# A change to a kernel

A Trainium2 kernel in raw Bass. Each change is traced through the code before it is run; then its result is given, and at the end why.

## The inputs

From the reference program:

~~~python
kernel_name = 'mk_metaformer_d1_conv_nhwc256_r4_10b186'
~~~

The reference program's inputs, by name, type and shape:

~~~text
x: float32 [32, 16, 16, 64]
L0_conv_w_q: float32 [1, 1, 64, 256]
L0_conv_w_k: float32 [1, 1, 64, 256]
L0_conv_w_v: float32 [1, 1, 64, 256]
L0_conv_w_local: float32 [3, 3, 256, 256]
L0_conv_b_local: float32 [256]
L0_conv_w_out: float32 [1, 1, 256, 64]
L0_conv_b_out: float32 [64]
L0_ffn_Wg: float32 [64, 8]
L0_ffn_bg: float32 [8]
L0_ffn_W1: float32 [8, 64, 256]
L0_ffn_b1: float32 [8, 256]
L0_ffn_W2: float32 [8, 256, 64]
L0_ffn_b2: float32 [8, 64]
~~~

## The kernel

This version passes the check below. Parts that the changes do not touch are left out, as marked.

~~~python
import numpy as np
import concourse.bass as bass
from concourse import mybir
from contextlib import ExitStack
F32 = mybir.dt.float32
F16 = mybir.dt.float16
U32 = mybir.dt.uint32
ACT = mybir.ActivationFunctionType
ALU = mybir.AluOpType
AX = mybir.AxisListType
B, HI, WI, C = 32, 16, 16, 64
HEADS, DK, WSZ = 8, 32, 8
HC = HEADS * DK
E, HID = 8, 256
P = 128
WT = WSZ * WSZ
NT = B * HI * WI // P
TG = 4
NG = NT // TG
GT = TG * P
IG = GT // (HI * WI)
PAIRS = HEADS // 2
EP = E // 2
TAPS = 9
PADW = WI + 2
CH = E * HID // P
EPS_C, EPS_T = 1e-6, 1e-5
SCALE = DK ** -0.5
XS = 16.0
WS = 16.0
def at(g, per, extra):
    i, off = g
    static = off * per + extra
    return static if i is None else i * (2 * per) + static
def sh(g, d):
    return (g[0], g[1] + d)
def real(g):
    return g[0] is not None or 0 <= g[1] < NG
def is_step(g, s):
    return g[0] is None and g[1] == s
def tile(g, u):
    return sh(g, u // TG), u % TG
def idx(g, per, extra=0):
    return at(g, per, extra)
def wait(eng, sem, value):
    if isinstance(value, int) and value <= 0:
        return
    eng.wait_ge(sem, value)
def steps(eng, body, first, last):
    for s in range(first, 4):
        body((None, s))
    with eng.Fori(2, NG // 2 - 1) as i:
        body((i, 0))
        body((i, 1))
    for s in range(NG - 2, last + 1):
        body((None, s))
def expert(c):
    return 2 * (c // 4) + c % 2, (c % 4) // 2
N2 = NT - 4 * TG
TP = (TAPS + 1) // 2
QT = NT // 4
GATE = 21
def program(nc, x, w_q, w_k, w_v, w_local, b_local, w_out, b_out, wg, bg, w1, b1, w2, b2, out):
    ctx = ExitStack()
    with ctx:
        def sb(name, shape, dt=F32):
            return ctx.enter_context(nc.sbuf_tensor(name, shape, dt))
        def sem(name):
            return ctx.enter_context(nc.semaphore(name))
        ident = sb("ident", [P, P])
        ident16 = sb("ident16", [P, P], F16)
        iota8 = sb("iota8", [P, E])
        sel = sb("sel", [2 * E, EP, P], F16)
        wq_sb = sb("wq_sb", [C, HC])
        wk_sb = sb("wk_sb", [C, HC])
# ... lines 76 to 89 left out
        g32 = sb("g32", [P, HEADS * C])
        g_hi = sb("g_hi", [P, HEADS * C], F16)
        g_lo = sb("g_lo", [P, HEADS * C], F16)
        cv32 = sb("cv32", [C, TAPS * C])
        cv = sb("cv", [P, TAPS, 2, C], F16)
        wvo = sb("wvo", [P, PAIRS, C])
        w1_sb = sb("w1_sb", [P, E * HID])
        w1_hi = sb("w1_hi", [P, E * HID], F16)
        w1_lo = sb("w1_lo", [P, E * HID], F16)
        wg_sb = sb("wg_sb", [P, E])
        wg_hl = sb("wg_hl", [P, 2, E], F16)
        w2_sb = sb("w2_sb", [P, E, 2, C])
        x_sb = sb("x_sb", [P, NT, C])
        x1 = sb("x1", [P, NT, C])
        st = sb("st", [P, NT, 6])
        mean = sb("mean", [P, NT])
        rstd = sb("rstd", [P, NT])
        va = sb("va", [P, NT])
        vb = sb("vb", [P, NT])
        vc = sb("vc", [P, NT])
        xn = sb("xn", [P, 2, TG, 2, C])
        hl = sb("hl", [P, 2, TG, 2, C], F16)
        xsp = sb("xsp", [P, 2, IG, PADW, PADW], F16)
        bd = sb("bd", [P, 2, TG * 2, 2, WT])
        bt = sb("bt", [P, 2, TG * 2, P])
        aa = sb("aa", [P, 2, PAIRS, GT])
        sc = sb("sc", [P, 2, HEADS, WT])
        pe_ = sb("pe_", [P, 2, HEADS, WT])
        pn = sb("pn", [P, 2, HEADS * WT])
        pt = sb("pt", [P, 2, PAIRS, P])
        mx = sb("mx", [P, 2, HEADS])
        sm = sb("sm", [P, 2, HEADS])
        rs = sb("rs", [P, 2, HEADS])
        zs = sb("zs", [P, 2, TG, PAIRS, P])
        ys = sb("ys", [P, 2, GT])
        tmp = sb("tmp", [P, 2, TG, C])
        xs2 = sb("xs2", [P, 2, GT], F16)
        lg = sb("lg", [P, 2, TG, E])
        top = sb("top", [P, 2, TG, 8])
        topi = sb("topi", [P, 2, TG, 8], U32)
        topf = sb("topf", [P, 2, TG, 2])
        gap = sb("gap", [P, 2, TG])
        th = sb("th", [P, 2, TG])
        w12 = sb("w12", [P, 2, TG, 2])
        oh = sb("oh", [P, 2, 2, TG, E])
        wd = sb("wd", [P, 2, TG, E])
        wdh = sb("wdh", [P, 2, TG, 2, E], F16)
        wdT = sb("wdT", [2 * E, 2, GT], F16)
        wb = zs[:].rearrange("p b t a c -> p b t (a c)")
        wl = wloc[:].rearrange("p k t o -> p k (t o)")
        hh = wl[:, 0, 0:4 * GT].rearrange("p (a b) -> p a b", a=4)
        yw = wl[:, 1, 0:EP * GT].rearrange("p (a b) -> p a b", a=EP)
        acc = sb("acc", [P, 2, GT])
        ob = sb("ob", [P, 2, TG, C])
        banks = [ctx.enter_context(nc.psum_tensor(f"bank{i}", [P, 512], F32)) for i in range(8)]
# ... lines 145 to 160 left out
        cols_done = sem("cols_done")
        cols_ready = sem("cols_ready")
        vlT_done = sem("vlT_done")
        vlT_ready = sem("vlT_ready")
        cw_done = sem("cw_done")
        cw_ready = sem("cw_ready")
        ybias_ready = sem("ybias_ready")
        cv_ready = sem("cv_ready")
        cv_in = sem("cv_in")
        gatew_ready = sem("gatew_ready")
        dself = sem("dself")
        pself = sem("pself")
        w1_ready = sem("w1_ready")
        sq_in = sem("sq_in")
        sq_done = sem("sq_done")
        zeroed = sem("zeroed")
        norm_ready = sem("norm_ready")
        x16_done = sem("x16_done")
        xt32_done = sem("xt32_done")
        xsp_ready = sem("xsp_ready")
        bd_ready = sem("bd_ready")
        a_done = sem("a_done")
        a_ready = sem("a_ready")
        bt_done = sem("bt_done")
        bt_ready = sem("bt_ready")
        dots_done = sem("dots_done")
        mx_ready = sem("mx_ready")
        sub_ready = sem("sub_ready")
        exp_ready = sem("exp_ready")
        sum_ready = sem("sum_ready")
        rs_ready = sem("rs_ready")
        pn_ready = sem("pn_ready")
        pt_done = sem("pt_done")
        pt_ready = sem("pt_ready")
        z_done = sem("z_done")
        z_ready = sem("z_ready")
        conv_done = sem("conv_done")
        att_done = sem("att_done")
        y_ready = sem("y_ready")
        yt_done = sem("yt_done")
        x1_ready = sem("x1_ready")
        half_ready = sem("half_ready")
        st_ready = sem("st_ready")
        xt2_done = sem("xt2_done")
        xs2_ready = sem("xs2_ready")
        gate_done = sem("gate_done")
        gate_step = sem("gate_step")
        tanh_ready = sem("tanh_ready")
        wt_done = sem("wt_done")
        wt_ready = sem("wt_ready")
        wb_done = sem("wb_done")
        wb_ready = sem("wb_ready")
        h_done = sem("h_done")
        gelu_ready = sem("gelu_ready")
        ffn2_done = sem("ffn2_done")
        yw_ready = sem("yw_ready")
        acc_ready = sem("acc_ready")
        f_done = sem("f_done")
# ... lines 219 to 224 left out
        dots = [banks[0], banks[1]]
        ptb, zb = banks[2], banks[3]
        attb = banks[4]
        BTA, BTB, X16, XT32, A0, A1, YT, A2, A3 = range(9)
        turn = [banks[5 + k % 3] for k in range(9)]
        a_turn = (A0, A1, A2, A3)
        hidb = [banks[i] for i in range(4)]
# ... lines 232 to 234 left out
        def half(bank):
            return bank[:, 0:256].bitcast(F16)
        @block.sync
        def _(sp):
# ... lines 239 to 260 left out
            def body(g):
                prv = sh(g, -1)
                if real(prv):
                    b = prv[1] % 2
                    wait(sp, out_ready, at(prv, 1, 1))
                    sp.dma_start(out_tiles[:, bass.ds(idx(prv, TG), TG), :], ob[:, b]).then_inc(stored[b], 16)
# ... lines 267 to 270 left out
        def _(pool):
            nc.gpsimd.memset(ident[:], 0.0).then_inc(pself, 1)
            nc.gpsimd.iota(iota8[:], [[1, E]], base=0, channel_multiplier=0,
                           allow_small_or_imprecise_dtypes=True).then_inc(idn, 1)
            pool.wait_ge(pself, 1)
            nc.gpsimd.affine_select(out=ident[:], in_=ident[:], compare_op=ALU.not_equal, fill=1.0, base=0,
# ... lines 277 to 281 left out
            def body(g):
                if is_step(g, 2):
                    pool.wait_ge(w1_ready, 2)
                    nc.gpsimd.tensor_tensor(w1_lo[:], w1_sb[:], w1_hi[:], ALU.subtract).then_inc(w1_ready, 1)
                for u in range(TG):
                    t, v = tile(g, u)
# ... lines 288 to 291 left out
                    nc.gpsimd.tensor_tensor(pn[:, v % 2, :].rearrange("p (h j) -> p h j", h=HEADS), pe_[:, v % 2],
                                            rs[:, v % 2].unsqueeze(2).broadcast_to([P, HEADS, WT]),
                                            ALU.mult).then_inc(pn_ready, 1)
            steps(pool, body, 0, NG - 1)
            def experts(g):
                if not real(g):
                    return
                b = g[1] % 2
                wait(pool, f_done, at(g, 1, -1))
                wait(pool, yw_ready, at(g, EP, 2))
                nc.gpsimd.tensor_tensor(acc[:, b], yw[:, 0], yw[:, 1], ALU.add).then_inc(acc_ready, 1)
                for p in (2, 3):
                    wait(pool, yw_ready, at(g, EP, p + 1))
                    wait(pool, acc_ready, at(g, 3, p - 1))
                    nc.gpsimd.tensor_tensor(acc[:, b], acc[:, b], yw[:, p], ALU.add).then_inc(acc_ready, 1)
            steps(pool, experts, 0, NG - 1)
        @block.scalar
        def _(act):
            act.dma_start(wo_h[:], w_out[0, 0].rearrange("(h d) o -> d h o", d=DK)).then_inc(wout_in, 16)
            act.dma_start(wo_sb[:], w_out[0, 0].rearrange("(k i) o -> i k o", i=P)).then_inc(wout_in, 16)
            act.wait_ge(wT_done, 1)
            nc.scalar.copy(wkT[:], banks[1][0:DK, :].rearrange("p (h c) -> p h c", h=HEADS)).then_inc(qk_ready, 1)
            act.wait_ge(wT_done, 2)
            nc.scalar.copy(wvTh[:], banks[2][0:DK, :].rearrange("p (h c) -> p h c", h=HEADS)).then_inc(v_ready, 1)
            nc.scalar.copy(wvT[:], banks[3][:, 0:2 * C].rearrange("p (k c) -> p k c", k=2)).then_inc(v_ready, 1)
            act.wait_ge(sq_in, 1)
            nc.scalar.sqrt(vb[:, 0:QT], va[:, 0:QT]).then_inc(sq_done, 1)
            def gate_tanh(t):
                wait(act, gate_step, at(t, GATE, 7))
                nc.scalar.activation(th[:, t[1] % 2], gap[:, t[1] % 2], ACT.Tanh, scale=0.5).then_inc(tanh_ready, 1)
            def weights_out(t):
                wait(act, wt_done, at(t, 1, 1))
                wait(act, wb_done, at(t, EP, -EP))
                nc.scalar.copy(wdT[:, t[1] % 2], half(ring[1])[0:2 * E]).then_inc(wt_ready, 1)
            def spread_out(t, p):
                wait(act, wb_done, at(t, EP, p + 1))
                wait(act, yw_ready, at(t, EP, -EP))
                nc.scalar.copy(wb[:, t[1] % 2, p], ring[p % 2][:]).then_inc(wb_ready, 1)
            first = (None, 0)
            def body(g):
                nxt = sh(g, 1)
                if is_step(g, 0):
                    for j in range(2):
                        act.wait_ge(vl_done, j + 1)
                        nc.scalar.copy(vl[:, 2 * j:2 * j + 2], banks[2 + j][:].rearrange("p (m o) -> p m o", m=2)).then_inc(vl_ready, 1)
                    act.wait_ge(vl_done, 3)
                    nc.scalar.copy(vl[0:C, TP - 1], banks[4][0:C, 0:HC]).then_inc(vl_ready, 1)
                    for j in range(2):
                        act.wait_ge(vlT_done, j + 1)
                        nc.scalar.copy(vlT[:, 2 * j:2 * j + 2], vltb[j][:].rearrange("p (m a c) -> p m a c", m=2, a=2)).then_inc(vlT_ready, 1)
                    act.wait_ge(vlT_done, 3)
                    nc.scalar.copy(vlT[:, TP - 1, :, 0:C], vltb[2][:, 0:2 * C].rearrange("p (a c) -> p a c", a=2)).then_inc(vlT_ready, 1)
                    act.wait_ge(cw_done, 1)
                    nc.scalar.mul(cv32[:, 0:8 * C], banks[4][0:C, :], WS).then_inc(cw_ready, 1)
                    act.wait_ge(cw_done, 2)
                    nc.scalar.mul(cv32[:, 8 * C:], banks[3][0:C, 0:C], WS).then_inc(cw_ready, 1)
                if is_step(g, 2):
                    act.wait_ge(sq_in, 2)
                    nc.scalar.sqrt(vb[:, QT:], va[:, QT:]).then_inc(sq_done, 1)
                if is_step(g, 2):
                    act.wait_ge(ffnw, 16 * 6)
                    nc.scalar.mul(w1_sb[:], w1_sb[:], WS).then_inc(w1_ready, 1)
                    act.wait_ge(w1_ready, 1)
                    nc.scalar.copy(w1_hi[:], w1_sb[:]).then_inc(w1_ready, 1)
                if is_step(g, NG - 1):
                    act.wait_ge(sq_in, 3)
                    nc.scalar.sqrt(vb[:, 0:N2], va[:, 0:N2]).then_inc(sq_done, 1)
                for u in range(TG):
                    if real(nxt):
                        if u == 1:
                            wait(act, x16_done, at(nxt, 1, 1))
                            wait(act, conv_done, at(nxt, 1, -1))
                            if is_step(nxt, 0):
                                act.wait_ge(zeroed, 1)
                            b = nxt[1] % 2
                            src = half(turn[X16])
                            nc.scalar.copy(xsp[:, b, :, 1:1 + HI, 1:1 + WI],
                                           src.rearrange("p (m y c) -> p m y c", m=IG, y=HI)).then_inc(xsp_ready, 1)
                        if u in (2, 3):
                            for pr in (2 * (u - 2), 2 * (u - 2) + 1):
                                wait(act, a_done, at(nxt, PAIRS, pr + 1))
                                wait(act, dots_done, at(nxt, TG, -TG))
                                src = turn[a_turn[pr]]
                                dst = aa[:, nxt[1] % 2, pr, :].rearrange("p (n ty c) -> p ty n c", n=2, c=WSZ)
                                nc.scalar.mul(dst, src[:].rearrange("p (ty n c) -> p ty n c", n=2, c=WSZ),
                                              1.0 / WS).then_inc(a_ready, 1)
                    t, v = tile(g, u)
                    if real(t):
                        wait(act, sub_ready, at(t, TG, v + 1))
                        wait(act, pn_ready, at(t, TG, v - 1))
                        wait(act, sum_ready, at(t, TG, v - 1))
                        nc.scalar.activation(pe_[:, v % 2], sc[:, v % 2], ACT.Exp,
                                             scale=SCALE / XS / XS).then_inc(exp_ready, 1)
                    t, v = tile(g, u - 2)
                    if real(t):
                        wait(act, pt_done, at(t, TG, v + 1))
                        wait(act, z_done, at(t, TG, v - 1))
                        nc.scalar.copy(pt[:, v % 2], ptb[:].rearrange("p (a b) -> p a b", a=PAIRS)).then_inc(pt_ready, 1)
                    t, v = tile(g, u - 3)
                    if real(t):
                        wait(act, z_done, at(t, TG, v + 1))
                        wait(act, att_done, at(t, 1, -1))
                        nc.scalar.copy(zs[:, t[1] % 2, v], zb[:].rearrange("p (a b) -> p a b", a=PAIRS)).then_inc(z_ready, 1)
                    if is_step(g, NG) and u == 2:
                        gate_tanh(first)
                    if is_step(g, NG) and u == 3:
                        weights_out(first)
                    prv = sh(g, -1)
                    if u == TG - 1 and real(prv):
                        wait(act, att_done, at(prv, 1, 1))
                        wait(act, yt_done, at(prv, 1, -1))
                        nc.scalar.activation(ys[:, prv[1] % 2, :], attb[:], ACT.Identity, scale=1.0 / (XS * WS), bias=ybias[:, 0:1]).then_inc(y_ready, 1)
                if is_step(g, NG):
                    for p in range(EP):
                        spread_out(first, p)
            steps(act, body, -1, NG)
            def experts(g):
                nxt = sh(g, 1)
                if is_step(g, 1):
                    act.wait_ge(sq_in, 4)
                    nc.scalar.sqrt(vb[:, N2:], va[:, N2:]).then_inc(sq_done, 1)
                for j in range(CH // 2):
                    if real(g):
                        for c in (2 * j, 2 * j + 1):
                            e, k = expert(c)
                            wait(act, h_done, at(g, CH, c + 1))
                            wait(act, ffn2_done, at(g, CH // 2, (c - 4) // 2 + 1))
                            nc.scalar.activation(hh[:, c % 4], hidb[c % 4][:], ACT.Gelu, scale=1.0 / (XS * WS),
                                                 bias=cols[:, 2 * e + k:2 * e + k + 1]).then_inc(gelu_ready, 1)
                    if j == 3 and real(nxt):
                        gate_tanh(nxt)
                    if j == 5 and real(nxt):
                        weights_out(nxt)
                    if j in (6, 7) and real(nxt):
                        spread_out(nxt, 2 * (j - 6))
                        spread_out(nxt, 2 * (j - 6) + 1)
            steps(act, experts, 0, NG - 1)
        @block.vector
        def _(dve):
            n = [0]
            def link(ins):
                n[0] += 1
                ins.then_inc(dself, 1)
                dve.wait_ge(dself, n[0])
            def rsqrt(eps, count, lo, hi, between=None):
                me, qe, mo, qo = (st[:, lo:hi, k] for k in (1, 2, 4, 5))
                m, r, a, b_, v = (t[:, lo:hi] for t in (mean, rstd, va, vb, vc))
                link(nc.vector.tensor_tensor(m, me, mo, ALU.add))
                link(nc.vector.tensor_tensor(a, me, mo, ALU.subtract))
                link(nc.vector.tensor_tensor(b_, qe, qo, ALU.add))
                link(nc.vector.tensor_scalar(m, m, 0.5, None, ALU.mult))
                link(nc.vector.tensor_tensor(a, a, a, ALU.mult))
                link(nc.vector.tensor_scalar(b_, b_, 1.0 / C, eps, ALU.mult, ALU.add))
                link(nc.vector.scalar_tensor_tensor(v, a, 0.25, b_, ALU.mult, ALU.add))
                nc.vector.tensor_copy(a, v).then_inc(sq_in, 1)
                if between:
                    between()
                dve.wait_ge(sq_done, count)
                link(nc.vector.reciprocal(r, b_))
                link(nc.vector.tensor_tensor(b_, r, r, ALU.mult))
                link(nc.vector.tensor_tensor(a, b_, v, ALU.mult))
                link(nc.vector.tensor_scalar(a, a, -0.5 * XS, 1.5 * XS, ALU.mult, ALU.add))
                link(nc.vector.tensor_tensor(r, r, a, ALU.mult))
            def statistics(q):
                dve.wait_ge(xl[q], 16)
                for v in range(q * QT, (q + 1) * QT):
                    nc.vector.bn_stats(st[:, v, :], x_sb[:, v, :]).then_inc(half_ready, 1)
            def split_g():
                dve.wait_ge(g_done, 1)
                link(nc.vector.tensor_scalar(g32[:], banks[4][:], WS, None, ALU.mult))
                link(nc.vector.tensor_copy(g_hi[:], g32[:]))
                nc.vector.tensor_tensor(g_lo[:], g32[:], g_hi[:], ALU.subtract).then_inc(g_ready, 1)
            dve.wait_ge(wT_done, 1)
            nc.vector.tensor_copy(wqT[:], banks[0][0:DK, :].rearrange("p (h c) -> p h c", h=HEADS)
# ... lines 466 to 469 left out
            def normalise(g, src, dup, hb):
# ... lines 471 to 482 left out
                nc.vector.tensor_tensor(hl[:, b, :, 1, :], xn[:, b, :, 0, :], hl[:, b, :, 0, :],
                                        ALU.subtract).then_inc(norm_ready, 1)
            def gate(t, residual_high=None):
                b = t[1] % 2
                done = [0]
                def step(ins):
                    done[0] += 1
                    ins.then_inc(gate_step, 1)
                def after():
                    wait(dve, gate_step, at(t, GATE, done[0]))
# ... lines 493 to 514 left out
                for k in range(2):
                    step(nc.vector.tensor_scalar(w12[:, b, :, k], th[:, b], (-0.5, 0.5)[k], 0.5, ALU.mult, ALU.add))
                after()
                for k in range(2):
                    step(nc.vector.tensor_tensor(oh[:, b, k], oh[:, b, k],
                                                 w12[:, b, :, k].unsqueeze(2).broadcast_to([P, TG, E]), ALU.mult))
                after()
                step(nc.vector.tensor_tensor(wd[:, b], oh[:, b, 0], oh[:, b, 1], ALU.add))
# ... lines 523 to 525 left out
                after()
                step(nc.vector.tensor_tensor(wdh[:, b, :, 1], wd[:, b], wdh[:, b, :, 0], ALU.subtract))
                assert done[0] == GATE
            def second_xs(t):
                wait(dve, xt2_done, at(t, 1, 1))
                wait(dve, h_done, at(t, CH, -CH))
                nc.vector.tensor_copy(xs2[:, t[1] % 2], half(ring[0])).then_inc(xs2_ready, 1)
            first, second = (None, 0), (None, 1)
            def body(g):
                nxt, prv2, nn = sh(g, 1), sh(g, -2), sh(g, 2)
                if is_step(g, -1):
                    dve.wait_ge(wvo_done, 1)
                    nc.vector.tensor_scalar(wvo[:], banks[0][:, 0:PAIRS * C].rearrange("p (a c) -> p a c", a=PAIRS),
                                            WS, None, ALU.mult).then_inc(wvo_ready, 1)
                if is_step(g, 0):
                    dve.wait_ge(cols_done, 1)
                    nc.vector.tensor_copy(cols[:], banks[1][:, 0:23]).then_inc(cols_ready, 1)
# ... lines 543 to 549 left out
                    dve.wait_ge(cv_ready, 1)
                    nc.vector.tensor_tensor(cv[0:C, :, 1, :], cvt, cv[0:C, :, 0, :], ALU.subtract).then_inc(cv_ready, 1)
                if is_step(g, 2):
                    dve.wait_ge(half_ready, NT + 2 * 4)
                    rsqrt(EPS_C, 2, QT, NT)
                if is_step(g, 3):
                    dve.wait_ge(ffnw, 16 * 6)
                    link(nc.vector.tensor_scalar(wg_sb[:], wg_sb[:], WS, None, ALU.mult))
                    link(nc.vector.tensor_copy(wg_hl[:, 0], wg_sb[:]))
                    nc.vector.tensor_tensor(wg_hl[:, 1], wg_sb[:], wg_hl[:, 0], ALU.subtract).then_inc(gatew_ready, 1)
                    dve.wait_ge(idn, 3)
                    nc.vector.tensor_tensor(
                        sel[:].rearrange("k p (e c) -> k (p e) c", e=2),
                        ident[0:2 * E, 0:E].unsqueeze(2).broadcast_to([2 * E, E, C]),
                        ident[0:2 * E, E:2 * E].unsqueeze(2).broadcast_to([2 * E, E, C]), ALU.add).then_inc(gatew_ready, 1)
                if is_step(g, NG - 1):
                    dve.wait_ge(st_ready, N2 // TG)
                    rsqrt(EPS_T, 3, 0, N2)
                for u in range(TG):
                    t, v = tile(g, u)
                    if real(t):
                        src = dots[v % 2][:].rearrange("p (h j) -> p h j", h=HEADS)
                        wait(dve, dots_done, at(t, TG, v + 1))
                        nc.vector.tensor_reduce(mx[:, v % 2], src, axis=AX.X, op=ALU.max).then_inc(mx_ready, 1)
                        wait(dve, mx_ready, at(t, TG, v + 1))
                        wait(dve, exp_ready, at(t, TG, v - 1))
                        nc.vector.tensor_tensor(sc[:, v % 2], src, mx[:, v % 2].unsqueeze(2).broadcast_to([P, HEADS, WT]),
                                                ALU.subtract).then_inc(sub_ready, 1)
                    t, v = tile(g, u - 1)
                    if real(t):
                        wait(dve, exp_ready, at(t, TG, v + 1))
                        nc.vector.reduce_sum(sm[:, v % 2], pe_[:, v % 2], axis=AX.X).then_inc(sum_ready, 1)
                        wait(dve, sum_ready, at(t, TG, v + 1))
                        wait(dve, pn_ready, at(t, TG, v - 1))
                        nc.vector.reciprocal(rs[:, v % 2], sm[:, v % 2]).then_inc(rs_ready, 1)
                    if u == 1 and real(nxt):
                        b = nxt[1] % 2
                        src = turn[XT32][:].rearrange("p (t y n c) -> p t y n c", t=TG, y=WSZ, n=2)
                        dst = bd[:, b].rearrange("p (t n) k (y c) -> p t y n k c", n=2, y=WSZ)
                        wait(dve, xt32_done, at(nxt, 1, 1))
                        wait(dve, dots_done, at(nxt, TG, -TG))
                        if is_step(nxt, 0):
                            dve.wait_ge(zeroed, 2)
                        for k in range(2):
                            nc.vector.tensor_copy(dst[k * C:(k + 1) * C, :, :, :, k, :], src[k * C:(k + 1) * C]).then_inc(bd_ready, 1)
                    if u == 2 and real(prv2):
                        src = turn[YT][:].rearrange("p (t k c) -> p t k c", t=TG, k=2)
                        b = prv2[1] % 2
                        wait(dve, yt_done, at(prv2, 1, 1))
                        xs = x_sb[:, bass.ds(idx(prv2, TG), TG), :]
                        xd = x1[:, bass.ds(idx(prv2, TG), TG), :]
                        nc.vector.tensor_tensor(tmp[:, b], src[:, :, 0], xs, ALU.add).then_inc(x1_ready, 1)
                        wait(dve, x1_ready, at(prv2, 2, 1))
                        nc.vector.tensor_tensor(xd, src[:, :, 1], tmp[:, b], ALU.add).then_inc(x1_ready, 1)
                        wait(dve, x1_ready, at(prv2, 2, 2))
                        for v in range(TG):
                            ins = nc.vector.bn_stats(st[:, idx(prv2, TG, v), :], x1[:, idx(prv2, TG, v), :])
                        ins.then_inc(st_ready, 1)
                    if u == 0 and real(g):
                        for k in range(2):
                            wait(dve, bt_done, at(g, 2, k + 1))
                            wait(dve, z_done, at(g, TG, -TG))
                            nc.vector.tensor_copy(bt[:, g[1] % 2, k * TG:(k + 1) * TG],
                                                  turn[BTA + k][:].rearrange("p (a b) -> p a b", a=TG)).then_inc(bt_ready, 1)
                    if is_step(g, 1) and u < 3:
                        statistics(u + 1)
                    if is_step(g, NG - 1) and u == 3:
                        normalise(first, x1, False, NT + 2 * NG)
                    if is_step(g, NG):
                        if u == 0:
                            second_xs(first)
                        if u == 1:
                            gate(first)
                        if u == 3:
                            normalise(second, x1, False, NT + 2 * NG)
                    if u == 3:
                        if real(nn):
                            wait(dve, xt32_done, at(nn, 1, -1))
                            normalise(nn, x_sb, True, QT if g[0] is None and g[1] < 1 else NT)
            steps(dve, body, -2, NG + 1)
            def experts(g):
                nxt, nn, prv = sh(g, 1), sh(g, 2), sh(g, -1)
                if is_step(g, 1):
                    dve.wait_ge(st_ready, NG)
                    rsqrt(EPS_T, 4, N2, NT)
                def pair_out(t, p):
                    wait(dve, ffn2_done, at(t, CH // 2, 2 * p + 2))
                    wait(dve, wb_ready, at(t, EP, p + 1))
                    wait(dve, acc_ready, at(t, 3, (-2, -2, -1, 0)[p]))
                    nc.vector.scalar_tensor_tensor(yw[:, p], outb[p % 2][:], cols[:, 16 + p:17 + p], wb[:, t[1] % 2, p],
                                                   ALU.add, ALU.mult).then_inc(yw_ready, 1)
                halves = ring[0][:].rearrange("p (t k c) -> p t k c", t=TG, k=2)
                def residual_high():
                    wait(dve, f_done, at(prv, 1, 1))
                    nc.vector.tensor_tensor(tmp[:, prv[1] % 2], halves[:, :, 0], x1[:, bass.ds(idx(prv, TG), TG), :],
                                            ALU.add).then_inc(o_step, 1)
                for j in range(CH // 2):
                    if j == 0:
                        if real(prv):
                            pair_out(prv, 3)
                        if real(nxt):
                            second_xs(nxt)
                    if j in (2, 4, 6) and real(g):
                        pair_out(g, j // 2 - 1)
                    if j == 3:
# ... lines 655 to 658 left out
                        if real(prv):
# ... lines 660 to 662 left out
                            nc.vector.tensor_tensor(ob[:, b], halves[:, :, 1], tmp[:, b], ALU.add).then_inc(out_ready, 1)
                    if j == 7 and real(nn):
                        wait(dve, xt2_done, at(nn, 1, -1))
                        normalise(nn, x1, False, NT + 2 * NG)
            steps(dve, experts, 0, NG)
        @block.tensor
        def _(pe):
            pe.wait_ge(wqkv_in, 48)
            pe.wait_ge(idn, 2)
            for bank, w in ((banks[0], wq_sb), (banks[1], wk_sb), (banks[2], wv_sb)):
                for h in range(HEADS):
                    last = nc.tensor.transpose(bank[0:DK, h * C:(h + 1) * C], w[:, h * DK:(h + 1) * DK], ident[0:C, 0:C])
                if w is wk_sb:
                    last.then_inc(wT_done, 1)
            for k in range(2):
                last = nc.tensor.transpose(banks[3][:, k * C:(k + 1) * C], wv_sb[:, k * P:(k + 1) * P], ident[0:C, 0:C])
            last.then_inc(wT_done, 1)
            pe.wait_ge(qk_ready, 2)
# ... lines 681 to 692 left out
            def conv_weights():
# ... lines 694 to 704 left out
                pe.wait_ge(rows_in, 16 * 5)
                nc.tensor.transpose(banks[1][:, 0:23], rows[:], ident[0:23, 0:23]).then_inc(cols_done, 1)
                pe.wait_ge(wvo_ready, 1)
                for m in range(TP):
# ... lines 709 to 730 left out
            def do_a(nxt, pr):
                b = nxt[1] % 2
                bank = turn[a_turn[pr]]
                rhs = xsp[:, b, :, 1:1 + HI, 1:1 + WI]
                for hv, wsp in enumerate((g_hi, g_lo)):
                    last = nc.tensor.matmul(bank[:], wsp[:, pr * P:(pr + 1) * P], rhs, start=(hv == 0), stop=(hv == 1))
                last.then_inc(a_done, 1)
            def second_xt(t):
                wait(pe, norm_ready, at(t, 1, NG + 1))
                wait(pe, wb_ready, at(t, EP, -1))
                for k in range(TG):
                    last = nc.tensor.transpose(half(ring[0])[:, k * P:(k + 1) * P],
                                               hl[:, t[1] % 2, k].rearrange("p a c -> p (a c)"), ident16[:])
                last.then_inc(xt2_done, 1)
            def gate_logits(t):
                wait(pe, xs2_ready, at(t, 1, 1))
                wait(pe, wb_ready, at(t, EP, 0))
                for v in range(TG):
                    last = nc.tensor.matmul(ring[1][:, v * 2 * E:(v + 1) * 2 * E], xs2[:, t[1] % 2, v * P:(v + 1) * P],
                                            wg_hl[:].rearrange("p k e -> p (k e)"), start=True, stop=True)
                last.then_inc(gate_done, 1)
            def weights_t(t):
                wait(pe, gate_step, at(t, GATE, GATE))
                for k in range(TG):
                    last = nc.tensor.transpose(half(ring[1])[0:2 * E, k * P:(k + 1) * P],
                                               wdh[:, t[1] % 2, k].rearrange("p a e -> p (a e)"), ident16[:])
                last.then_inc(wt_done, 1)
            def spread(t, p):
                wait(pe, wt_ready, at(t, 1, 1))
                if p == 0:
                    wait(pe, out_ready, at(sh(t, -2), 1, 1))
                wait(pe, wb_ready, at(t, EP, p - 1))
                nc.tensor.matmul(ring[p % 2][:], sel[:, p], wdT[:, t[1] % 2], start=True, stop=True).then_inc(wb_done, 1)
            first = (None, 0)
            def body(g):
# ... lines 766 to 768 left out
                if is_step(g, NG):
                    pe.wait_ge(gatew_ready, 2)
                    pe.wait_ge(bt_ready, 2 * NG)
                for u in range(TG):
                    t, v = tile(g, u)
                    if real(t):
                        b = t[1] % 2
                        if v == 0:
                            wait(pe, a_ready, at(t, PAIRS, PAIRS))
                            wait(pe, bd_ready, at(t, 2, 2))
                        wait(pe, sub_ready, at(t, TG, v - 1))
# ... lines 780 to 787 left out
                    if u == 0 and real(g):
                        for k in range(2):
                            if k == 0 and real(sh(g, -3)):
                                wait(pe, x1_ready, at(sh(g, -3), 2, 2))
                            if k == 1:
                                wait(pe, a_ready, at(g, PAIRS, 3))
                            for a in range(TG):
                                last = nc.tensor.transpose(turn[BTA + k][:, a * P:(a + 1) * P],
                                                           bd[:, g[1] % 2, k * TG + a].rearrange("p a j -> p (a j)"), ident[:])
                            last.then_inc(bt_done, 1)
                    if u == 1:
                        if real(prv):
# ... lines 800 to 809 left out
                        if real(nxt):
                            wait(pe, norm_ready, at(nxt, 1, 1))
                            wait(pe, a_ready, at(nxt, PAIRS, 0))
                            for k in range(TG):
                                last = nc.tensor.transpose(half(turn[X16])[:, k * P:(k + 1) * P],
                                                           hl[:, nb, k].rearrange("p a c -> p (a c)"), ident16[:])
                            last.then_inc(x16_done, 1)
                            wait(pe, bt_ready, at(nxt, 2, -1))
                            for k in range(TG):
                                last = nc.tensor.transpose(turn[XT32][:, k * P:(k + 1) * P],
                                                           xn[:, nb, k].rearrange("p a c -> p (a c)"), ident[:])
                            last.then_inc(xt32_done, 1)
                    if u == 2:
                        if real(nxt):
                            if is_step(nxt, 0):
                                pe.wait_ge(g_ready, 1)
                            wait(pe, xsp_ready, at(nxt, 1, 1))
                            wait(pe, bt_ready, at(nxt, 2, 0))
                            do_a(nxt, 0)
                            do_a(nxt, 1)
                        if real(prv2):
                            if real(nxt):
                                wait(pe, bd_ready, at(nxt, 2, 2))
                            else:
                                wait(pe, bt_ready, 2 * NG)
                                wait(pe, x1_ready, at(prv2, 2, 0))
                            wait(pe, y_ready, at(prv2, 1, 1))
                            for k in range(TG):
                                last = nc.tensor.transpose(turn[YT][:, k * P:(k + 1) * P], ys[:, prv2[1] % 2, k * P:(k + 1) * P], ident[:])
                            last.then_inc(yt_done, 1)
                    if u == 0 and is_step(g, NG):
                        second_xt(first)
                    if u == 3:
                        if is_step(g, NG):
                            weights_t(first)
                        if real(nxt):
                            wait(pe, a_ready, at(nxt, PAIRS, 1))
                            do_a(nxt, 2)
                            wait(pe, a_ready, at(nxt, PAIRS, 2))
                            do_a(nxt, 3)
                        if real(prv):
                            wait(pe, z_ready, at(prv, TG, TG))
                            for k in range(2):
                                for hf in range(2):
                                    pr = 2 * hf + k
                                    last = nc.tensor.matmul(attb[hf * C:(hf + 1) * C, :], wvo[:, pr], zs[:, prv[1] % 2, :, pr, :],
                                                            start=False, stop=(k == 1), skip_group_check=True)
                            last.then_inc(att_done, 1)
                        if is_step(g, NG):
                            for p in range(EP):
                                spread(first, p)
                    t, v = tile(g, u - 2)
                    if real(t):
                        wait(pe, pn_ready, at(t, TG, v + 1))
                        wait(pe, pt_ready, at(t, TG, v))
                        for pr in range(PAIRS):
                            last = nc.tensor.transpose(ptb[:, pr * P:(pr + 1) * P], pn[:, v % 2, pr * P:(pr + 1) * P], ident[:])
                        last.then_inc(pt_done, 1)
                    t, v = tile(g, u - 3)
                    if real(t):
                        wait(pe, pt_ready, at(t, TG, v + 1))
                        wait(pe, bt_ready, at(t, 2, 2))
                        wait(pe, z_ready, at(t, TG, v))
                        zo = zb[:].rearrange("p (a y n c) -> p a y n c", a=PAIRS, y=WSZ, n=2)
                        for w in range(2):
                            last = nc.tensor.matmul(zo[:, :, :, w, :], bt[:, t[1] % 2, 2 * v + w],
                                                    pt[:, v % 2, :, w * WT:(w + 1) * WT], start=True, stop=True)
                        last.then_inc(z_done, 1)
            steps(pe, body, -1, NG + 1)
            pe.wait_ge(w1_ready, 3)
            def experts(g):
                nxt, prv = sh(g, 1), sh(g, -1)
                def ffn2(t, j):
                    for c in (2 * j, 2 * j + 1):
                        e, k = expert(c)
                        hf = (e % 2) * C
                        wait(pe, gelu_ready, at(t, CH, c + 1))
                        if k == 0 and c % 2 == 0:
                            wait(pe, yw_ready, at(t, EP, c // 4 - 1))
                        last = nc.tensor.matmul(outb[(c // 4) % 2][hf:hf + C, :], w2_sb[:, e, k], hh[:, c % 4],
                                                start=(k == 0), stop=(k == 1))
                    last.then_inc(ffn2_done, 1)
                for j in range(CH // 2):
                    if real(g):
                        for c in (2 * j, 2 * j + 1):
                            e, k = expert(c)
                            if c == 0:
                                wait(pe, xs2_ready, at(g, 1, 1))
                            wait(pe, gelu_ready, at(g, CH, c - 3))
                            o = (2 * e + k) * P
                            nc.tensor.matmul(hidb[c % 4][:], w1_hi[:, o:o + P], xs2[:, g[1] % 2], start=True, stop=False)
                            nc.tensor.matmul(hidb[c % 4][:], w1_lo[:, o:o + P], xs2[:, g[1] % 2], start=False,
                                             stop=True).then_inc(h_done, 1)
                    if j == 0 and real(prv):
                        ffn2(prv, CH // 2 - 1)
                    if j > 0 and real(g):
                        ffn2(g, j - 1)
                    if j == 0 and real(nxt):
                        second_xt(nxt)
                    if j == 1 and real(nxt):
                        gate_logits(nxt)
                    if j == 3 and real(prv):
                        wait(pe, acc_ready, at(prv, 3, 3))
                        if not real(nxt):
                            wait(pe, out_ready, at(prv, 1, 0))
                            wait(pe, wb_ready, EP * NG)
                        for k in range(TG):
                            last = nc.tensor.transpose(ring[0][:, k * P:(k + 1) * P], acc[:, prv[1] % 2, k * P:(k + 1) * P], ident[:])
                        last.then_inc(f_done, 1)
                    if j == 5 and real(nxt):
                        weights_t(nxt)
                    if j in (6, 7) and real(nxt):
                        spread(nxt, 2 * (j - 6))
                        spread(nxt, 2 * (j - 6) + 1)
            steps(pe, experts, 0, NG)
_INS = ['x', 'L0_conv_w_q', 'L0_conv_w_k', 'L0_conv_w_v', 'L0_conv_w_local', 'L0_conv_b_local', 'L0_conv_w_out',
        'L0_conv_b_out', 'L0_ffn_Wg', 'L0_ffn_bg', 'L0_ffn_W1', 'L0_ffn_b1', 'L0_ffn_W2', 'L0_ffn_b2']
def kernel(**inputs):
# ... lines 928 to 931 left out
    for name in _INS:
# ... lines 933 to 936 left out
        args.append(nc.dram_tensor(f"in_{name}", a.shape, mybir.dt.from_np(a.dtype), kind="ExternalInput").ap())
    args.append(nc.dram_tensor("out", (B * HI * WI, C), F32, kind="ExternalOutput").ap())
# ... lines 939 to 942 left out
~~~

## The check

Each version is built for the chip and then run in the instruction-level simulator with its race detector on. The run must end, and the outputs must be finite and agree with the reference within bounds. A version can fail by a data race, a semaphore race, a deadlock, NaN or inf, wrong values, a read of memory that it has not written, or a refusal by the build. The simulator fills memory that was never written with NaN and refuses most reads of bytes that still belong to an earlier tile.

## Change 1, to the kernel above

~~~diff
--- before.py
+++ after.py
@@ -27,6 +27,7 @@
 EPS_C, EPS_T = 1e-6, 1e-5
 SCALE = DK ** -0.5
 XS = 16.0
+PS = 4096.0
 WS = 16.0
 def at(g, per, extra):
     i, off = g
@@ -111,12 +112,12 @@
         hl = sb("hl", [P, 2, TG, 2, C], F16)
         xsp = sb("xsp", [P, 2, IG, PADW, PADW], F16)
         bd = sb("bd", [P, 2, TG * 2, 2, WT])
-        bt = sb("bt", [P, 2, TG * 2, P])
+        bt = sb("bt", [P, 2, 2, TG * 2, P], F16)
         aa = sb("aa", [P, 2, PAIRS, GT])
         sc = sb("sc", [P, 2, HEADS, WT])
         pe_ = sb("pe_", [P, 2, HEADS, WT])
         pn = sb("pn", [P, 2, HEADS * WT])
-        pt = sb("pt", [P, 2, PAIRS, P])
+        pt = sb("pt", [P, 2, 2, PAIRS, P], F16)
         mx = sb("mx", [P, 2, HEADS])
         sm = sb("sm", [P, 2, HEADS])
         rs = sb("rs", [P, 2, HEADS])
@@ -182,6 +183,7 @@
         a_done = sem("a_done")
         a_ready = sem("a_ready")
         bt_done = sem("bt_done")
+        bt_high = sem("bt_high")
         bt_ready = sem("bt_ready")
         dots_done = sem("dots_done")
         mx_ready = sem("mx_ready")
@@ -191,6 +193,7 @@
         rs_ready = sem("rs_ready")
         pn_ready = sem("pn_ready")
         pt_done = sem("pt_done")
+        pt_high = sem("pt_high")
         pt_ready = sem("pt_ready")
         z_done = sem("z_done")
         z_ready = sem("z_ready")
@@ -375,6 +378,12 @@
                                 dst = aa[:, nxt[1] % 2, pr, :].rearrange("p (n ty c) -> p ty n c", n=2, c=WSZ)
                                 nc.scalar.mul(dst, src[:].rearrange("p (ty n c) -> p ty n c", n=2, c=WSZ),
                                               1.0 / WS).then_inc(a_ready, 1)
+                    if u == 0 and real(g):
+                        for k in range(2):
+                            wait(act, bt_done, at(g, 2, k + 1))
+                            wait(act, z_done, at(g, TG, -TG))
+                            nc.scalar.copy(bt[:, g[1] % 2, 0, k * TG:(k + 1) * TG],
+                                           turn[BTA + k][:].rearrange("p (a b) -> p a b", a=TG)).then_inc(bt_high, 1)
                     t, v = tile(g, u)
                     if real(t):
                         wait(act, sub_ready, at(t, TG, v + 1))
@@ -386,13 +395,13 @@
                     if real(t):
                         wait(act, pt_done, at(t, TG, v + 1))
                         wait(act, z_done, at(t, TG, v - 1))
-                        nc.scalar.copy(pt[:, v % 2], ptb[:].rearrange("p (a b) -> p a b", a=PAIRS)).then_inc(pt_ready, 1)
+                        nc.scalar.mul(pt[:, v % 2, 0], ptb[:].rearrange("p (a b) -> p a b", a=PAIRS), PS).then_inc(pt_high, 1)
                     t, v = tile(g, u - 3)
                     if real(t):
                         wait(act, z_done, at(t, TG, v + 1))
                         wait(act, att_done, at(t, 1, -1))
-                        nc.scalar.copy(zs[:, t[1] % 2, v], zb[:].rearrange("p (a b) -> p a b", a=PAIRS)).then_inc(z_ready, 1)
-                    if is_step(g, NG) and u == 2:
+                        nc.scalar.mul(zs[:, t[1] % 2, v], zb[:].rearrange("p (a b) -> p a b", a=PAIRS), 1.0 / PS).then_inc(z_ready, 1)
+                    if is_step(g, NG) and u == 1:
                         gate_tanh(first)
                     if is_step(g, NG) and u == 3:
                         weights_out(first)
@@ -575,6 +584,12 @@
                         wait(dve, exp_ready, at(t, TG, v - 1))
                         nc.vector.tensor_tensor(sc[:, v % 2], src, mx[:, v % 2].unsqueeze(2).broadcast_to([P, HEADS, WT]),
                                                 ALU.subtract).then_inc(sub_ready, 1)
+                    t, v = tile(g, u - 3)
+                    if real(t):
+                        wait(dve, pt_high, at(t, TG, v + 1))
+                        wait(dve, z_done, at(t, TG, v - 1))
+                        nc.vector.scalar_tensor_tensor(pt[:, v % 2, 1], ptb[:].rearrange("p (a b) -> p a b", a=PAIRS), PS,
+                                                       pt[:, v % 2, 0], ALU.mult, ALU.subtract).then_inc(pt_ready, 1)
                     t, v = tile(g, u - 1)
                     if real(t):
                         wait(dve, exp_ready, at(t, TG, v + 1))
@@ -607,10 +622,10 @@
                         ins.then_inc(st_ready, 1)
                     if u == 0 and real(g):
                         for k in range(2):
-                            wait(dve, bt_done, at(g, 2, k + 1))
-                            wait(dve, z_done, at(g, TG, -TG))
-                            nc.vector.tensor_copy(bt[:, g[1] % 2, k * TG:(k + 1) * TG],
-                                                  turn[BTA + k][:].rearrange("p (a b) -> p a b", a=TG)).then_inc(bt_ready, 1)
+                            wait(dve, bt_high, at(g, 2, k + 1))
+                            nc.vector.tensor_tensor(bt[:, g[1] % 2, 1, k * TG:(k + 1) * TG],
+                                                    turn[BTA + k][:].rearrange("p (a b) -> p a b", a=TG),
+                                                    bt[:, g[1] % 2, 0, k * TG:(k + 1) * TG], ALU.subtract).then_inc(bt_ready, 1)
                     if is_step(g, 1) and u < 3:
                         statistics(u + 1)
                     if is_step(g, NG - 1) and u == 3:
@@ -872,8 +887,10 @@
                         wait(pe, z_ready, at(t, TG, v))
                         zo = zb[:].rearrange("p (a y n c) -> p a y n c", a=PAIRS, y=WSZ, n=2)
                         for w in range(2):
-                            last = nc.tensor.matmul(zo[:, :, :, w, :], bt[:, t[1] % 2, 2 * v + w],
-                                                    pt[:, v % 2, :, w * WT:(w + 1) * WT], start=True, stop=True)
+                            for xh, ph in ((0, 0), (0, 1), (1, 0)):
+                                last = nc.tensor.matmul(zo[:, :, :, w, :], bt[:, t[1] % 2, xh, 2 * v + w],
+                                                        pt[:, v % 2, ph, :, w * WT:(w + 1) * WT],
+                                                        start=(xh == ph), stop=(xh == 1))
                         last.then_inc(z_done, 1)
             steps(pe, body, -1, NG + 1)
             pe.wait_ge(w1_ready, 3)
~~~

### Trace

1. The hunks, in order.
 - `PS = 4096.0` is new.
 - `bt` becomes `[P,2,2,8,128]` F16 and `pt` becomes `[P,2,2,4,128]` F16, with axis 2 (in both) as high/low.
 - Semaphores `bt_high` and `pt_high` are new.
 - ACT at u=0 copies `turn[BTA+k]` into `bt[..,0,..]`.
 - ACT writes `pt[..,0]` as `PS*ptb` and signals `pt_high`. `zs` is scaled by `1/PS`. `gate_tanh(first)` moves from u=2 to u=1.
 - DVE gets a new block for tile u-3 that writes `pt[..,1]` and signals `pt_ready`.
 - DVE writes `bt[..,1,..]` after `bt_high`. Its waits on `bt_done` and `z_done` are gone.
 - PE runs three matmuls per window w into `zb`.

2. Space. `bt` was 2·8·128·4 = 8192 B and is now 2·2·8·128·2 = 8192 B. `pt` was 2·4·128·4 = 4096 B and is now 2·2·4·128·2 = 4096 B. Growth is zero. The two semaphores go onto a list below the 256 on the core, of which some are reserved.

3. Operands. `scalar_tensor_tensor(pt low, ptb, PS, pt high, mult, subtract)` has one PSUM and one SBUF tensor input. The Trainium skill's PSUM page allows at most one tensor input from PSUM, and this has one. The argument order matches `scalar_tensor_tensor(v, a, 0.25, b_, ...)`. The narrow outputs are in SBUF, so the PSUM write-width rule is not touched. The bt subtract also has one PSUM input. No GpSimd instruction touches PSUM. Both matmul operands are F16 and N is 4·64 = 256.

4. Accumulation flags. The pairs are (0,0): start, no stop; (0,1): neither; (1,0): stop. Does the start of w=1 damage w=0? It clears the bank's bits, but w=0 has already issued its last matmul, and the skill's PSUM page says only bits are cleared, not data. Columns of w=0 and w=1 are disjoint. The groups are sequential, so no partial sum is lost.

5. Arithmetic. The products are xh·ph + xh·pl + xl·ph; the missing xl·pl is about 2^-22 relative. Softmax `pn` is at most 1, so `PS*pn` ≤ 4096, below F16's 65504. `bt` holds normalised x times 16, on the order of 100 at most. The low parts are `4096*p - high` and `x - high`. Tiny probabilities lose only an absolute error far below 1e-6 after division by 4096. `zs` gets exactly `1/PS`, and PS is a power of two. The scale closes.

6. Hazards on `bt`. Take g=5, slot 1. ACT waits `bt_done` ≥ 11, 12 and `z_done` ≥ 16, so groups 0..3 are read out; slot 1 last held group 3. DVE waits `bt_high` ≥ 11, 12, whose increments follow ACT's `z_done` wait, so the low half inherits the ordering. PE waits `bt_ready` ≥ 12 before z of group 5, and that covers both halves. For g=0, `z_done` ≥ -4 is skipped and nothing was there.

7. Banks 5 and 6 after BTA/BTB. Does PE overwrite while ACT reads? XT32 (bank 5) waits `bt_ready` at(nxt,2,-1) = 2g+1, and A0 (bank 6) waits 2g+2. DVE signals these after reading, and it reads after `bt_high`, so ACT has finished. ACT and DVE never read one bank together: DVE on bank k waits for ACT's completion there, while ACT may be on the other bank.
 The removed `bt_done` wait also protected `bd` against the next write; it is still implied through `bt_high`.

8. Hazards on `pt` and `ptb`. Let n be the global tile. ACT for tile m waits `pt_done` ≥ m+1 and `z_done` ≥ m-1, so tile m-2 is consumed; z of m-2 followed DVE's read of its high half through `pt_ready`. DVE waits `pt_high` ≥ m+1. PE's transpose of m+1 waits `pt_ready` ≥ m+1, so both readers of `ptb` are done. z waits `pt_ready` ≥ m+1. Tile 0: high part from ACT at u=2, low part from DVE at u=3, z on PE at u=3; each byte is written before its read. Tile 63 is handled at g=16, u=2, where `tile(g,-1)` gives (15,3), real.

9. Is there a cycle in steady state? At trip n, DVE's new block waits `pt_high` of tile n-3, made by ACT in trip n-1. That needs PE's transpose of n-3 in trip n-1, which needs `pt_ready` of n-4 from DVE trip n-1, and `pn` of n-3, whose `rs` came in DVE trip n-2. PE trip n then gets `pt_ready` of n-3 after DVE has passed only `sub(n)` and this block. ACT's z wait in trip n-1 is for tile n-4, whose `pt_ready` came in DVE trip n-1. Every edge goes backwards or to an earlier place in the same trip.

10. At u=0 ACT blocks on `bt_done` before `exp(n)`. PE needs `sub_ready` of n-2, all 4 `a_ready` of the group (ACT's previous u=3), `bd_ready` from DVE's previous u=1 and, where group g-3 is real, its `x1_ready` from DVE's previous u=2. None needs ACT's current exp. DVE waits for `bt_high` after its sum of n-1, and ACT's exp of n-1 is one trip older. No cycle.

11. The `rsqrt` rendezvous at steps 2 and NG-1. DVE blocks for ACT's sqrt before doing low part n-3. ACT must first finish trip n-1: the high part of n-3 and z of n-4. The latter uses the low part of n-4, done by DVE in trip n-1. It completes.

12. The tail, g=NG=16. DVE's `gate(first)` at u=1 needs tanh. ACT before the moved call at u=1 must do the high part of tile 63 and `zs` of tile 62. The transpose of 63 and z of 62 need `pt_ready` ≥ 63, given by DVE's block at u=1, ahead of `gate`. Then tanh waits `gate_step` ≥ 7, which `gate` produces. Had ACT held tanh behind `zs` of 63, that would need DVE's u=2 block; the move avoids it. At u=2 DVE writes low 63, PE runs z, ACT writes `zs` 63, and PE's att at u=3 finds `z_ready` 64.
 The printed lines omit the call of `gate_logits(first)`; its position is unchanged, and its waits (`xs2_ready` 1) are met at DVE u=0.

13. Does the expert phase reuse banks 2 and 3 safely? PE passes `pt_ready` ≥ 64 and `z_ready` ≥ 64 before `hidb`, so DVE and ACT are done with them. At the start, ACT's `cw` read of bank 3 precedes `pt_high`, then `pt_ready`, then z, so that order holds as well.

14. Forecast. No fault was met. The riskiest new access is DVE's second read of `ptb` against PE's next transpose, closed by `wait(pe, pt_ready, at(t, TG, v))`; the riskiest ordering is the tail tanh, closed by its move to u=1. What remains open is the hidden gate and conv lines and the tightness of the bounds. The version is expected to pass.

Verdict before the run: it passes the check (chance of passing: 87 in 100).

### Result

The version passed the check.

## Why change 1 passed

A near version deadlocked:

~~~text
DeadlockException: Deadlock detected!
simulate(): machine quiescent with 13 timeline(s) still parked — deadlock:
  Core 0: DVE waits for ACT, ACT waits for PE, PE waits for DVE.
  The program has branches, so an instruction said to be still to come may never run.
  Core 0: DVE is stuck at I-2671 (TensorScalarPtr, kernel.py:525): tanh_ready (Sem168) is 0 and must be >= 1. ACT I-934 (Activation, kernel.py:324) would add 1, but comes 2 instructions after I-931, where ACT is stuck; 7 more instructions would add to it.
[cut]
~~~

From that version to this one:

~~~diff
--- before.py
+++ after.py
@@ -402,5 +402,5 @@
                         wait(act, att_done, at(t, 1, -1))
                         nc.scalar.mul(zs[:, t[1] % 2, v], zb[:].rearrange("p (a b) -> p a b", a=PAIRS), 1.0 / PS).then_inc(z_ready, 1)
-                    if is_step(g, NG) and u == 2:
+                    if is_step(g, NG) and u == 1:
                         gate_tanh(first)
                     if is_step(g, NG) and u == 3:
~~~

The easiest place to break was the tail, step `NG`, where `gate(first)` on DVE at u=1 waits for ACT's tanh. The new DVE block now supplies `pt_ready`. Its u=1 run covers tile 62 and comes before `gate(first)`; the run for tile 63 is at u=2, after it.

In this version ACT reaches tanh at u=1. Before it, ACT needs only the transpose of tile 63 and z of tile 62, and both are met by `pt_ready` ≥ 63. `if is_step(g, NG) and u == 1:` therefore keeps the order acyclic.

The near version called `gate_tanh(first)` at u=2. That is after the `zs` write, which waits `z_done` ≥ 64. PE's z of tile 63 waits `pt_ready` ≥ 64, whose increment stands behind `gate(first)` on DVE.

The message shows this ring: "DVE waits for ACT, ACT waits for PE, PE waits for DVE", with `tanh_ready` 0 where 1 is needed. ACT is stuck at I-931, ahead of tanh I-934. That I-931 is the `zs` write of tile 63 is likely; the shown text does not name it.

The deciding rule comes from the code: each engine's stream meets its waits in order, and no wait may depend on an increment behind itself. Before the change ACT alone made `pt_ready`, ahead of both the `zs` write and tanh, so u=2 was safe.

The trace in hindsight. The forecast was right. Step 12 decided it: it placed low 63 at DVE's u=2, after `gate`, and named the ring that tanh behind `zs` of 63 would form. The near run confirms that ring.

`bt_done` 11 and 12 and `z_done` 16 at g=5, `pt_ready` 63 and 64 at the tail, and 8192 B and 4096 B all hold.

Step 12 relied on the left-out call of `gate_logits(first)`, and step 14 left the gate and conv lines and the bounds open. The pass settles those for the checker. The chip is not run.

To carry over. When a semaphore's increment moves to another engine, walk the prologue and tail calls on both engines, and check that no blocking call there stands ahead of an increment that its own answer needs.
